# A change to a kernel

A Trainium2 kernel in raw Bass for eight cores. Each change is traced through the code before it is run; then its result is given, and at the end why.

## The inputs

From the reference program:

~~~python
kernel_name = 'mk_seq_preln_d1_jaxref_2048_5c7816'
def setup_inputs(seed: int = 0):
    np.random.seed(seed)
    _w = jnp.asarray
    def _L0_attn_setup():
        import jax, jax.numpy as jnp
        import numpy as np
        B, S, H = (2, 2048, 2048)
        NH, HD = (16, H // 16)
        WINDOW = 1024
        THETA = 10000.0
        EPS = 1e-06
        def rmsnorm(x, w):
            var = jnp.mean(jnp.square(x), axis=-1, keepdims=True)
            return x * jax.lax.rsqrt(var + EPS) * w
        def rope(x, cos, sin):
            d2 = x.shape[-1] // 2
            x1, x2 = (x[..., :d2], x[..., d2:])
            c = cos[None, :, None, :]
            s = sin[None, :, None, :]
            return jnp.concatenate([x1 * c - x2 * s, x2 * c + x1 * s], axis=-1)
        key = jax.random.key(seed)
        k1, k2, k3 = jax.random.split(key, 3)
        sc = 1.0 / np.sqrt(H)
        return {'hidden_states': jax.random.normal(k1, (B, S, H), dtype=jnp.float32), 'Wqkv': jax.random.normal(k2, (H, 3 * H), dtype=jnp.float32) * sc, 'q_norm_w': jnp.ones((H,), dtype=jnp.float32), 'k_norm_w': jnp.ones((H,), dtype=jnp.float32), 'Wo': jax.random.normal(k3, (H, H), dtype=jnp.float32) * sc}
    _L0_attn_in = _L0_attn_setup()
    def _L0_ffn_setup():
        import jax, jax.numpy as jnp
        import numpy as np
        def ternary_quantize(t, threshold, scale):
            return jnp.where(t > threshold, scale, jnp.where(t < -threshold, -scale, 0.0)).astype(t.dtype)
        key = jax.random.key(seed)
        k1, k2, k3 = jax.random.split(key, 3)
        B, S, D = (4, 4096, 2048)
        x = jax.random.normal(k1, (B, S, D), dtype=jnp.float32)
        weight = jax.random.normal(k2, (D, D), dtype=jnp.float32) * 0.02
        rram_variation = jax.random.normal(k3, (D, D), dtype=jnp.float32) * 0.05
        return {'x': x, 'weight': weight, 'rram_variation': rram_variation}
    _L0_ffn_in = _L0_ffn_setup()
    _d = {
        "L0_attn_hidden_states": _L0_attn_in["hidden_states"],
        "L0_attn_Wqkv": _L0_attn_in["Wqkv"],
        "L0_attn_q_norm_w": _L0_attn_in["q_norm_w"],
        "L0_attn_k_norm_w": _L0_attn_in["k_norm_w"],
        "L0_attn_Wo": _L0_attn_in["Wo"],
        "L0_ffn_weight": _L0_ffn_in["weight"],
        "L0_ffn_rram_variation": _L0_ffn_in["rram_variation"],
    }
    _x0 = _d["L0_attn_hidden_states"]
    _d["L0_attn_hidden_states"] = jax.random.normal(jax.random.fold_in(jax.random.key(seed), 1), (1, 8192, 2048), dtype=_x0.dtype)
    del _x0
    return _d
~~~

## The kernel

This version passes the check below. Parts that the changes do not touch are left out, as marked.

~~~python
import numpy as np
import ml_dtypes
import concourse.bass as bass
import concourse.mybir as mybir
from concourse.bass_utils import run_bass_kernel_spmd
F32 = mybir.dt.float32
BF16 = mybir.dt.bfloat16
AF = mybir.ActivationFunctionType
ALU = mybir.AluOpType
bfdt = ml_dtypes.bfloat16
NCORES = 8
S, D = 8192, 2048
NH = 16
NT = 16
NQ = 8
LN_EPS = 1e-5
RMS_EPS = 1e-6
THETA = 10000.0
NEG = -1e30
V0, Q0, K0, V1, V2, V3, END = 0, 16, 48, 112, 128, 144, 160
BLOCKS = ([(8, V0, Q0)] + [(c, Q0 + 8 * c, Q0 + 8 * (c + 1)) for c in range(4)]
          + [(4 + c, K0 + 16 * c, K0 + 16 * (c + 1)) for c in range(4)]
          + [(9, V1, V2), (10, V2, V3), (11, V3, END)])
HEADS = [12, 13, 14, 15, 0, 1, 2, 3, 4, 5, 6, 7, 8, 9, 10, 11]
POS = {h: p for p, h in enumerate(HEADS)}
VLAG = 1
NSTEP = NH * NQ
NPAIR = NSTEP // 2
NFF = 64
NFF_B = 44
NFF_K = 56
FF_LATE = {6: 56, 7: 57, 8: 58, 9: 59, 15: 60, 16: 61, 17: 62, 18: 63}
FF_AT = {}
ROPEQ_AT = {}
def plan():
# ... lines 36 to 41 left out
    for g in range(53, 96):
        if g not in ROPEQ_AT:
            slots += [g] * (2 if g == 64 else 1)
    slots += list(range(97, 109))
    assert len(slots) == NFF_K and sum(g < 96 for g in slots) == NFF_B
# ... lines 47 to 49 left out
def build_nc():
    nc = bass.Bass("TRN2", target_bir_lowering=False)
    x_d = nc.dram_tensor("x_all", [NT * 128, D], F32, kind="ExternalInput").ap()
    wqkv_d = nc.dram_tensor("wqkv", [12, 128, 8192], F32, kind="ExternalInput").ap()
    wo_d = nc.dram_tensor("wo", [4, 128, 8192], F32, kind="ExternalInput").ap()
    wfT_d = nc.dram_tensor("wfT", [4, 128, 8192], F32, kind="ExternalInput").ap()
    rrT_d = nc.dram_tensor("rrT", [4, 128, 8192], F32, kind="ExternalInput").ap()
    qkw_d = nc.dram_tensor("qkw", [128, 2 * NH], F32, kind="ExternalInput").ap()
    cos_d = nc.dram_tensor("cosT", [128, 2048], F32, kind="ExternalInput").ap()
    sin_d = nc.dram_tensor("sinT", [128, 2048], F32, kind="ExternalInput").ap()
    role_d = nc.dram_tensor("role", [1, 1], mybir.dt.int32, kind="ExternalInput").ap()
    mask_d = nc.dram_tensor("mask", [128, 1280], BF16, kind="ExternalInput").ap()
    y_d = nc.dram_tensor("y", [NQ * 128, D], F32, kind="ExternalOutput").ap()
    vhbm = nc.dram_tensor("vhbm", [3, 128, 8192], BF16, kind="Internal").ap()
    qhbm = nc.dram_tensor("qhbm", [NH, 128, 1024], BF16, kind="Internal").ap()
    ffhbm = nc.dram_tensor("ffhbm", [4, 128, 8192], BF16, kind="Internal").ap()
    ident_dram = nc.inline_tensor(np.eye(128, dtype=bfdt), name="ident_c")
    ones_dram = nc.inline_tensor(np.ones((128, 128), dtype=bfdt), name="ones_c")
    bias_np = np.tile(np.array([LN_EPS, RMS_EPS, 128.0 * RMS_EPS], dtype=np.float32)[None, :], (128, 1))
    bias_dram = nc.inline_tensor(bias_np, name="bias_c")
    def sb(name, shape, dtype):
        return nc.alloc_sbuf_tensor(name, shape, dtype).ap()
    RA = sb("RA", [128, 32768], BF16)
    RB = sb("RB", [128, 32768], BF16)
    RC = sb("RC", [128, 16384], BF16)
    RW = sb("RW", [128, 16384], BF16)
# ... lines 76 to 78 left out
    ident = sb("ident", [128, 128], BF16)
    ones = sb("ones", [128, 128], BF16)
    qkw = sb("qkw_s", [128, 2 * NH], F32)
    bias = sb("bias", [128, 3], F32)
    bnst = sb("bnst", [128, 48], F32)
    mv = sb("mv", [128, 4], F32)
    std = sb("std", [128, 2], F32)
    rs = sb("rs", [128, 2], F32)
    nmr = sb("nmr", [128, 2], F32)
    negm = sb("negm", [128, 8], F32)
    rowsum = sb("rowsum", [128, 8], F32)
    rinv = sb("rinv", [128, 8], F32)
    thr = sb("thr", [128, 4], F32)
    role = sb("role_s", [1, 1], mybir.dt.int32)
    ps = nc.alloc_psum_tensor("ps", [128, 4096], F32).ap()
    psb = ps.bitcast(BF16)
    nc.const_aps.register(F32, LN_EPS, bias[:, 0:1])
    nc.const_aps.register(F32, RMS_EPS, bias[:, 1:2])
    nc.const_aps.register(F32, 128.0 * RMS_EPS, bias[:, 2:3])
    RA32, RB32, RC32, RW32 = (r.bitcast(F32) for r in (RA, RB, RC, RW))
    stg32 = stg.bitcast(F32)
    def xslot(t):
        return RB32[:, 2048 * (t % 4):2048 * (t % 4 + 1)]
    def xln(t):
        return RB[:, 16384 + 2048 * (t % 2):16384 + 2048 * (t % 2 + 1)]
    def xlnT(d, tok, n):
        return RA[:, 2048 * d + tok:2048 * d + tok + n]
    def rows(region, width, off, stride, n, m):
        return bass.AP(region.tensor, off, [[width, 128], [stride, n], [1, m]])
    def bank(b):
        return ps[:, 512 * b:512 * (b + 1)]
    def bankb(b, n):
        return psb[:, 1024 * b:1024 * b + n]
    def vbank(g):
        return bank({END - 6: 5, END - 5: 6, END - 4: 5, END - 3: 6, END - 2: 7, END - 1: 7}.get(g, g % 3))
    def wslot(b):
        return RW[:, 8192 * (b % 2):8192 * (b % 2 + 1)]
    def kT(h, tok, n):
        return RB[:, 2048 * h + tok:2048 * h + tok + n]
    def qT(p, tok, n):
        return RC[:, 1024 * p + tok:1024 * p + tok + n]
    def vstg(n):
        return stg[:, 512 * (n % 4):512 * (n % 4 + 1)]
    QACC = [3, 4]
    KACC = [6, 7, 3, 4]
    ONESB = [5, 5, 5, 6, 7, 3]
# ... lines 125 to 133 left out
    def sqs(n):
        return sq[:, 512 * (n % 2):512 * (n % 2 + 1)]
    def fw(k):
        if k < NFF_B // 2:
            return RB32[:, 12288 + 1024 * (k % 2):12288 + 1024 * (k % 2 + 1)]
        return RC32[:, 4096 + 1024 * (k % 2):4096 + 1024 * (k % 2 + 1)]
    def fr(k):
        if k < NFF_B // 2:
            return RB32[:, 14336 + 1024 * (k % 2):14336 + 1024 * (k % 2 + 1)]
        return RC32[:, 6144 + 1024 * (k % 2):6144 + 1024 * (k % 2 + 1)]
    def fo(u):
        if u >= NFF_K:
            return stg[:, 2048 + 512 * (u % 4):2048 + 512 * (u % 4 + 1)]
        return stg[:, 512 * (u % 8):512 * (u % 8 + 1)]
    mask_first, mask_last, mask_all = RW[:, 0:128], RW[:, 128:256], RW[:, 256:1280]
    def sm(n):
        c = 640 + 1152 * (n % 2)
        return RW32[:, c:c + 1152]
    sqb = sq.bitcast(BF16)
    def place(n, l):
        if n % 2 == 0:
            return 8 if l == 4 else l - (l > 4)
        return 0 if l == 4 else l + (l < 4)
    def prob(n):
        if n % 7 == 2:
            return stg[:, 2560:3712]
        if n % 7 == 3:
            return sqb[:, 0:1152]
        o = (5888, 7040, 0, 0, 10752, 11904, 13056)[n % 7]
        return RW[:, o:o + 1152]
    def pT_place(m):
        return (stg, 4096, 0) if m % 2 == 0 else (RW, 16384, 8192)
    def pT_even(m):
        r, w, o = pT_place(m)
        return rows(r, w, o, 256, 8, 128)
    def pT_odd_words(m):
        r, w, o = pT_place(m)
        return rows(stg32 if w == 4096 else RW32, w // 2, (o + 384) // 2, 128, 8, 64)
    def pT_ninth_words(m):
        r, w, o = pT_place(m)
        return rows(stg32 if w == 4096 else RW32, w // 2, (o + 2048) // 2, 192, 2, 64)
    def pT_in(m, u):
        r, w, o = pT_place(m)
        c0, c1 = (0, 128) if u == 0 else (128, 256) if u == 9 else (0, 256)
        return r[:, o + 256 * u + c0:o + 256 * u + c1]
    VBASE = [0, 8192, 24576]
    def vtile(h, t):
        c, o = h // 4, 128 * (h % 4)
        if c == 3:
            return RC[:, 8192 + 512 * t + o:8192 + 512 * t + o + 128]
        return RA[:, VBASE[c] + 512 * t + o:VBASE[c] + 512 * t + o + 128]
    def scores(n):
        return ps[:, 0:1152] if n % 2 == 0 else ps[:, 1408:2560]
    WOB = [24576, 0, 8192, 16384]
    def x2(j, c0, n):
        return RA32[:, 2048 * j + c0:2048 * j + c0 + n]
    def xq(j):
        return stg[:, 2048 * (j % 2):2048 * (j % 2 + 1)]
    def ffw(c, d):
        if c < 2:
            return RW[:, 8192 * c + 512 * d:8192 * c + 512 * (d + 1)]
        return RB[:, 8192 * (c - 2) + 512 * d:8192 * (c - 2) + 512 * (d + 1)]
    def sem(name):
        return nc.alloc_semaphore(name)
    c_in = [sem(f"c_in{i}") for i in range(5)]
    x_in = [sem(f"x_in{i}") for i in range(4)]
    ln_bn, ln_aggr, ln_std, ln_rcp, ln_rs, ln_out = (sem(n) for n in ("ln_bn", "ln_aggr", "ln_std", "ln_rcp", "ln_rs", "ln_out"))
    xt6_pe, xt7_pe, xt6_out, xt7_out = (sem(n) for n in ("xt6_pe", "xt7_pe", "xt6_out", "xt7_out"))
    w_in = [[sem(f"w_in{s}{k}") for k in range(4)] for s in range(2)]
    pj_mm, pj_free = sem("pj_mm"), sem("pj_free")
    v0_spill = [sem(f"v0_spill{i}") for i in range(4)]
    v_spill = [sem(f"v_spill{i}") for i in range(4)]
    rms_acc, hl_out, ones_mm, rms_std, tab = (sem(n) for n in ("rms_acc", "hl_out", "ones_mm", "rms_std", "tab"))
    rms_ln = sem("rms_ln")
    qtab_in = [sem("qtab_in0"), sem("qtab_in1")]
# ... lines 209 to 222 left out
        sem(n) for n in ("even_pe", "odd_pe", "ninth_pe", "even_out", "odd_out", "ninth_out", "pv_mm", "o_out"))
# ... lines 224 to 227 left out
        sem(n) for n in ("wo_mm", "x2_out", "l2_bn", "l2_aggr", "l2_std", "l2_thr", "l2_gt", "xq_out"))
    ff_mm, y_res = sem("ff_mm"), sem("y_res")
    xq_T = [sem("xq_T0"), sem("xq_T1")]
    y_out = [sem("y_out0"), sem("y_out1")]
    with nc.Block() as block:
        @block.sync
        def _(e):
            e.dma_start(out=bias[:], in_=bias_dram.ap()).then_inc(c_in[0], 16)
            e.dma_start(out=role[:], in_=role_d).then_inc(c_in[4], 16)
            e.dma_start(out=xslot(0), in_=x_d[0:128, :]).then_inc(x_in[0], 16)
            e.dma_start(out=ident[:], in_=ident_dram.ap()).then_inc(c_in[1], 16)
            e.dma_start(out=xslot(1), in_=x_d[128:256, :]).then_inc(x_in[1], 16)
            e.dma_start(out=ones[:], in_=ones_dram.ap()).then_inc(c_in[2], 16)
            e.wait_ge(w_in[0][2], 16)
            for t in range(2, NT):
                if t == 4:
                    e.dma_start(out=qkw[:], in_=qkw_d).then_inc(c_in[3], 16)
                if t >= 4:
                    e.wait_ge(ln_out, t - 3)
                e.dma_start(out=xslot(t), in_=x_d[128 * t:128 * (t + 1), :]).then_inc(x_in[t % 4], 16)
            def ff_load(k):
                c, i = divmod(k, 8)
                if k >= 2:
                    e.wait_ge(ff_out, 2 * k - 2)
                e.dma_start(out=fw(k), in_=wfT_d[c][:, 1024 * i:1024 * (i + 1)]).then_inc(fw_in[k % 2], 16)
                e.dma_start(out=fr(k), in_=rrT_d[c][:, 1024 * i:1024 * (i + 1)]).then_inc(fr_in[k % 2], 16)
            e.wait_ge(pj_mm, Q0 + 2)
            ff_load(0)
            e.wait_ge(pj_mm, Q0 + 4)
            ff_load(1)
            for g in range(Q0, V1):
                if g == Q0 + 20:
                    e.dma_start(out=q_rawc, in_=cos_d[:, 1024:2048]).then_inc(qtab_in[0], 16)
                    e.dma_start(out=q_raws, in_=sin_d[:, 1024:2048]).then_inc(qtab_in[1], 16)
                for u in FF_AT.get(g, []):
                    if u % 2 and u // 2 + 2 < NFF_K // 2:
                        if u // 2 + 2 == NFF_B // 2:
                            e.wait_ge(q_spill[1], 16 * 8)
# ... lines 266 to 277 left out
            for g in range(V1, V3):
                c, t = 1 + (g - V1) // 16, g % 16
                if g < V1 + 4:
                    s = slice(512 * t, 512 * (t + 1))
                    e.dma_start(out=k_rawc[:, s], in_=cos_d[:, s]).then_inc(ktab_in[t], 16)
                    e.dma_start(out=k_raws[:, s], in_=sin_d[:, s]).then_inc(ktab_in[t], 16)
                e.wait_ge(pj_free, g + 1)
                e.dma_start(out=vhbm[c][:, 512 * t:512 * (t + 1)], in_=vstg(g)).then_inc(v_spill[g % 4], 16)
            e.wait_ge(pj_mm, V3)
            e.dma_start(out=RW[:, 0:1280], in_=mask_d).then_inc(mask_in, 16)
            e.wait_ge(k_rope, 32)
            e.dma_start(out=rows(RC, 16384, 4096, 1024, 4, 1024),
                        in_=bass.AP(qhbm.tensor, 4 * 131072, [[1024, 128], [131072, 4], [1, 1024]])).then_inc(q_back[0], 16)
            e.wait_ge(pj_mm, END)
            for i in range(4):
                e.wait_ge(v0_spill[i], 16 * 4)
                e.wait_ge(v_spill[i], 16 * 8)
            for c, n in ((0, 4), (1, 18)):
                e.wait_ge(pv_mm, n)
                e.dma_start(out=RA[:, VBASE[c]:VBASE[c] + 8192], in_=vhbm[c]).then_inc(v_back[c], 16)
            e.wait_ge(pv_mm, 32)
            e.dma_start(out=rows(RC, 16384, 8192, 1024, 8, 1024),
                        in_=bass.AP(qhbm.tensor, 8 * 131072, [[1024, 128], [131072, 8], [1, 1024]])).then_inc(q_back[1], 16)
            e.wait_ge(pv_mm, 48)
            e.dma_start(out=RA[:, VBASE[2]:VBASE[2] + 8192], in_=vhbm[2]).then_inc(v_back[2], 16)
            for j in (4, 5):
                e.dma_start(out=x2(j, 0, 2048), in_=x_d[1024 + 128 * j:1152 + 128 * j, :]).then_inc(xr_in[j], 16)
            for c, j0 in ((0, 0), (1, 2), (2, 6)):
                e.wait_ge(pv_mm, 64 + 32 * c)
                for j in (j0, j0 + 1):
                    e.dma_start(out=x2(j, 0, 2048), in_=x_d[1024 + 128 * j:1152 + 128 * j, :]).then_inc(xr_in[j], 16)
            for i in range(2):
                e.wait_ge(ff_spill[i], 16 * 7)
# ... lines 311 to 313 left out
            for j in range(NQ):
                e.wait_ge(xq_out, j + 1)
                e.dma_start_transpose(out=rows(RC, 16384, 128 * j, 1024, 16, 128), in_=xq(j)).then_inc(xq_T[j % 2], 16)
            e.wait_ge(wo_mm, 32)
            e.dma_start(out=RB[:, 0:8192], in_=ffhbm[2]).then_inc(ff_back[2], 16)
# ... lines 319 to 327 left out
        def _(e):
            def w_load(b):
                c, g0, g1 = BLOCKS[b]
                if b >= 2:
                    e.wait_ge(pj_mm, BLOCKS[b - 2][2] + (6 if b == 9 else 0))
                for k in range(4):
                    if b == 10 and k == 3:
                        e.wait_ge(tab, 12)
                        ffl_load(28)
                        ffl_load(29)
                    if (6 <= b <= 8 and k) or b == 10:
                        e.wait_ge(pj_mm, BLOCKS[b - 2][2] + 3 * k + (2 if b == 10 else 0))
                    e.dma_start(out=wslot(b)[:, 2048 * k:2048 * (k + 1)],
                                in_=wqkv_d[c][:, 2048 * k:2048 * (k + 1)]).then_inc(w_in[b % 2][k], 16)
            w_load(0)
            for t in range(NT):
                if t == 10:
                    e.wait_ge(ln_out, 13)
                    w_load(1)
                e.wait_ge(pj_free, t + 1)
                e.dma_start(out=vhbm[0][:, 512 * t:512 * (t + 1)], in_=vstg(t)).then_inc(v0_spill[t % 4], 16)
            def ffl_load(k):
                c, i = divmod(k, 8)
                e.dma_start(out=fw(k), in_=wfT_d[c][:, 1024 * i:1024 * (i + 1)]).then_inc(fwl_in[k % 2], 16)
                e.dma_start(out=fr(k), in_=rrT_d[c][:, 1024 * i:1024 * (i + 1)]).then_inc(frl_in[k % 2], 16)
            def ffl_store(q):
                e.wait_ge(ff_out, 4 * q + 4)
                e.dma_start(out=ffhbm[q // 4][:, 2048 * (q % 4):2048 * (q % 4 + 1)],
                            in_=stg[:, 2048:4096]).then_inc(ffl_spill[q % 2], 16)
            for b in range(2, 11):
                w_load(b)
            e.wait_ge(ff_out, 58)
            ffl_load(30)
            ffl_store(14)
            ffl_load(31)
            w_load(11)
            ffl_store(15)
            def wo_load(c, k):
                e.dma_start(out=RB[:, WOB[c] + 2048 * k:WOB[c] + 2048 * (k + 1)],
                            in_=wo_d[c][:, 2048 * k:2048 * (k + 1)]).then_inc(wo_in[c], 16)
            for n in range(NSTEP):
                e.wait_ge(p_rcp, n + 1)
                e.tensor_scalar(out=prob(n), in0=prob(n), scalar1=rinv[:, n % 8:n % 8 + 1], scalar2=1.0, op0=ALU.mult,
                                op1=ALU.mult).then_inc(p_out, 1)
                if n >= 36 and n % 32 in (4, 8, 12, 16):
                    c = n // 32 - 1
                    e.wait_ge(s_mm, 32 * (c + 1))
                    wo_load(c, n % 32 // 4 - 1)
                if n in (106, 114, 122):
                    k = (n - 106) // 8
                    e.wait_ge(s_mm, 8 * (13 + k))
                    wo_load(3, k)
            e.wait_ge(s_mm, NSTEP)
            wo_load(3, 3)
        @block.tensor
        def _(e):
            e.wait_ge(c_in[1], 16)
            def w_wait(b, k):
                e.wait_ge(w_in[b % 2][k], 16 * (b // 2 + 1))
            def bank_free(g):
                if g >= 3:
                    e.wait_ge(pj_free, g - 2)
            def v_group(b, g, t):
                if g < END - 6:
                    bank_free(g)
                elif g == END - 6:
                    e.wait_ge(rms_std, 6)
                elif g in (END - 4, END - 3):
                    e.wait_ge(pj_free, g - 1)
                elif g == END - 1:
                    e.wait_ge(pj_free, g)
                for d in range(16):
                    if t == 0 and d % 4 == 0:
                        w_wait(b, d // 4)
                    m = e.matmul(vbank(g), xlnT(d, 128 * t, 128), wslot(b)[:, 512 * d:512 * (d + 1)],
                                 start=(d == 0), stop=(d == 15))
                m.then_inc(pj_mm, 1)
            def qk_group(b, g, hh, tok, first):
                bank_free(g)
                for d in range(16):
                    if first and d % 4 == 0:
                        w_wait(b, d // 4)
                    m = e.matmul(bank(g % 3), wslot(b)[:, 512 * d + 128 * hh:512 * d + 128 * (hh + 1)],
                                 xlnT(d, tok, 512), start=(d == 0), stop=(d == 15))
                m.then_inc(pj_mm, 1)
            def sum_rows(n, hl):
                if n == 0:
                    e.wait_ge(c_in[2], 16)
                e.wait_ge(hl_out, 2 * (n + 1))
                if n in (1, 2):
                    e.wait_ge(rms_std, n)
                e.matmul(bank(ONESB[n]), ones[:], hl[0], start=True, stop=False)
                e.matmul(bank(ONESB[n]), ones[:], hl[1], start=False, stop=True).then_inc(ones_mm, 1)
            e.wait_ge(c_in[4], 16)
            has_halo = e.value_load(role[0:1, 0:1])
            def program(halo):
                for t in range(NT + VLAG):
                    if t < NT:
                        e.wait_ge(ln_out, t + 1)
                        for d in range(16):
                            if d == 0 and t >= 1:
                                e.wait_ge(xt6_out, t)
                            if d == 8 and t >= 1:
                                e.wait_ge(xt7_out, t)
                            m = e.transpose(psb[:, 6144 + 128 * d:6144 + 128 * (d + 1)], xln(t)[:, 128 * d:128 * (d + 1)], ident[:])
                            if d == 7:
                                m.then_inc(xt6_pe, 1)
                        m.then_inc(xt7_pe, 1)
                    if t >= VLAG:
                        e.wait_ge(xt6_out, t - VLAG + 1)
                        e.wait_ge(xt7_out, t - VLAG + 1)
                        v_group(0, t - VLAG, t - VLAG)
                for c in range(4):
                    for hh in range(4):
                        for g in range(2):
                            qk_group(1 + c, Q0 + 8 * c + 2 * hh + g, hh, 1024 + 512 * g, hh == 0 and g == 0)
                for c in range(4):
                    for hh in range(4):
                        for g in range(4):
                            n = K0 + 16 * c + 4 * hh + g
                            qk_group(5 + c, n, hh, 512 * g, hh == 0 and g == 0)
                            if n == 49:
                                sum_rows(0, q_hl[0:2])
                            if n == 51:
                                sum_rows(1, q_hl[2:4])
                for c in range(3):
                    for t in range(NT if c < 2 else NT - 4):
                        n = V1 + 16 * c + t
                        v_group(9 + c, n, t)
                        if n in (113, 114):
                            for g in (2 * (n - 113), 2 * (n - 113) + 1):
                                sum_rows(2 + g, k_hl[2 * g:2 * g + 2])
                def q_ap(n):
                    p, j = divmod(n, NQ)
                    return qT(p, 128 * j, 128)
# ... lines 463 to 477 left out
                def s_ready(n):
                    p, j = divmod(n, NQ)
                    if j == 0:
                        e.wait_ge(k_rope, 2 * (p + 1))
                    if n == 32:
                        e.wait_ge(q_back[0], 16)
                    if n == 64:
                        e.wait_ge(q_back[1], 16)
                def s_wide(n):
                    if n % 2:
                        s_ready(n)
                    if n % 2 == 0:
                        s_part(n, 0, 0, 4)
                        s_part(n, -128, 5, 9).then_inc(s_mm, 1)
                    else:
                        s_part(n, 1536, 0, 4)
                        s_part(n, 1408, 5, 9)
                def s_last(n):
                    if n % 2 == 0:
                        s_ready(n)
                        s_part(n, 512, 4, 5)
                    else:
                        s_part(n, 896, 4, 5).then_inc(s_mm, 1)
                e.wait_ge(mask_in, 16)
                e.wait_ge(pj_free, END - 6)
                def wo_part(n, p0, p1):
                    j, c = divmod(n, 4)
                    for p in range(p0, p1):
                        h = HEADS[p]
                        m = e.matmul(bank(n % 4), qT(p, 128 * j, 128), RB[:, WOB[c] + 512 * h:WOB[c] + 512 * (h + 1)],
                                     start=(p == 0), stop=(p == NH - 1))
                    if p1 == NH:
                        m.then_inc(wo_mm, 1)
# ... lines 511 to 524 left out
                def t_tile(col, n, l):
                    b = 128 * place(n, l)
                    return e.transpose(psb[:, col:col + 128], prob(n)[:, b:b + 128], ident[:])
                def t_even(m):
                    e.wait_ge(p_out, 2 * m + 1)
                    if m == 0:
                        e.wait_ge(pj_free, END - 3)
                    else:
                        e.wait_ge(ninth_out, m)
                    for l in range(8):
                        mm = t_tile(5120 + 128 * l, 2 * m, l)
                    mm.then_inc(even_pe, 1)
                def t_ninth(m):
                    e.wait_ge(p_out, 2 * m + 2)
                    e.wait_ge(even_out, m + 1)
                    t_tile(5120, 2 * m, 8)
                    t_tile(5248, 2 * m + 1, 8).then_inc(ninth_pe, 1)
                def t_odd(m):
                    if m == 0:
                        e.wait_ge(pj_free, END - 2)
                    else:
                        e.wait_ge(odd_out, m)
                    for l in range(8):
                        mm = t_tile(6144 + 128 * l, 2 * m + 1, l)
                    mm.then_inc(odd_pe, 1)
                def attention():
# ... lines 551 to 554 left out
                    for k in range(NPAIR + 4):
# ... lines 556 to 568 left out
                        if k >= 4:
                            if k == 4:
                                e.wait_ge(pj_free, END)
                            pv_part(k - 4)
                        if 0 <= k - 2 < NPAIR:
# ... lines 574 to 599 left out
                for c in range(4):
                    for j in range(NQ):
# ... lines 602 to 610 left out
                        for d in range(16):
                            m = e.matmul(bank((n + 4) % 8), qT(d, 128 * j, 128), ffw(c, d), start=(d == 0), stop=(d == 15))
                        m.then_inc(ff_mm, 1)
            with e.If(has_halo == 0):
# ... lines 615 to 618 left out
        def _(e):
            e.wait_ge(c_in[0], 16)
            def v_evac(g):
                e.wait_ge(pj_mm, g + 1)
                if g < Q0 and g >= 4:
                    e.wait_ge(v0_spill[g % 4], 16 * (g // 4))
                if g == V1:
                    e.wait_ge(ff_spill[0], 16 * 7)
                if V1 + 4 <= g < V3:
                    e.wait_ge(v_spill[g % 4], 16 * ((g - V1) // 4))
                dst = vstg(g) if g < V3 else RC[:, 8192 + 512 * (g - V3):8192 + 512 * (g - V3 + 1)]
                e.copy(dst, vbank(g)).then_inc(pj_free, 1)
            for t in range(NT + VLAG + 1):
                if t < NT:
                    e.wait_ge(ln_aggr, t + 1)
                    e.activation(out=std[:, t % 2:t % 2 + 1], in_=mv[:, 2 * (t % 2) + 1:2 * (t % 2) + 2], func=AF.Sqrt,
                                 bias=LN_EPS).then_inc(ln_std, 1)
                if 1 <= t <= NT:
                    e.wait_ge(xt7_pe, t)
                    e.copy(rows(RA, 32768, 2048 * 8 + 128 * (t - 1), 2048, 8, 128),
                           bankb(7, 1024)).then_inc(xt7_out, 1)
                if t < NT:
                    e.wait_ge(ln_rs, t + 1)
                    if t >= 2:
                        e.wait_ge(xt7_pe, t - 1)
                    e.activation(out=xln(t), in_=xslot(t), func=AF.Identity, scale=rs[:, t % 2:t % 2 + 1],
                                 bias=nmr[:, t % 2:t % 2 + 1]).then_inc(ln_out, 1)
                if t >= VLAG + 1:
                    v_evac(t - VLAG - 1)
            def rms_log(n, dst, scale, b):
                e.wait_ge(ones_mm, n + 1)
                e.activation(out=dst, in_=bank(ONESB[n]), func=AF.Ln, scale=scale, bias=b).then_inc(rms_ln, 1)
            def rms_root(n, dst):
                e.wait_ge(rms_ln, n + 1)
                e.activation(out=dst, in_=dst, func=AF.Exp, scale=-0.5).then_inc(rms_std, 1)
            e.wait_ge(c_in[3], 16)
            for g in range(Q0, V1):
                k = g - Q0
                if g < K0:
                    h, tg = k // 2, k % 2
                    dst, wcol = qT(POS[h], 512 * tg, 512), qkw[:, h:h + 1]
                else:
                    h, tg = (g - K0) // 4, (g - K0) % 4
                    dst, wcol = kT(h, 512 * tg, 512), qkw[:, NH + h:NH + h + 1]
                e.wait_ge(pj_mm, g + 1)
                if g == K0 + 32:
                    e.wait_ge(ones_mm, 2)
# ... lines 666 to 672 left out
                if k >= 2:
                    e.wait_ge(rms_acc, k - 1)
                e.activation(out=sqs(k), in_=bank(g % 3), func=AF.Square).then_inc(pj_free, 1)
                if g == 50:
                    rms_log(0, q_root[0], 1.0 / 16.0, 128.0 * RMS_EPS)
# ... lines 678 to 697 left out
            def p_part(i):
                e.wait_ge(s_max, i + 1)
                if i >= 7 and i % 2:
                    e.wait_ge(ninth_pe, (i - 7) // 2 + 1)
                elif i >= 7:
                    e.wait_ge(odd_pe, (i - 7) // 2 + 1)
                if i >= 8:
                    e.wait_ge(p_rcp, i - 7)
                e.activation(out=prob(i), in_=sm(i), func=AF.Exp, scale=-1.0, bias=negm[:, i % 8:i % 8 + 1],
                             accum_out=rowsum[:, i % 8:i % 8 + 1]).then_inc(p_exp, 1)
# ... lines 708 to 710 left out
            for k in range(NPAIR + 4):
# ... lines 712 to 716 left out
                if 0 <= m < NPAIR:
                    e.wait_ge(ninth_pe, m + 1)
                    if m >= 2:
                        e.wait_ge(pv_mm, 2 * m - 2)
                    e.copy(pT_ninth_words(m), ps[:, 2560:2688].rearrange("p (l c) -> p l c", l=2)).then_inc(ninth_out, 1)
                    e.wait_ge(odd_pe, m + 1)
                    e.copy(pT_odd_words(m), ps[:, 3072:3584].rearrange("p (l c) -> p l c", l=8)).then_inc(odd_out, 1)
                if k < NPAIR:
                    p_part(2 * k + 1)
                if k < 2:
                    v_evac(END - 3 + 2 * k)
                if k >= 5 and k % 2:
                    qd = (k - 5) // 2
                    e.wait_ge(pv_mm, 4 * qd + 4)
                    e.copy(qT(qd // 2, 512 * (qd % 2), 512), bank(7)).then_inc(o_out, 1)
            for j in range(NQ):
                e.wait_ge(l2_aggr, j + 1)
                e.activation(out=std[:, j % 2:j % 2 + 1], in_=mv[:, 2 * (j % 2) + 1:2 * (j % 2) + 2], func=AF.Sqrt,
                             bias=LN_EPS).then_inc(l2_std, 1)
        @block.vector
        def _(e):
            for t in range(NT + 1):
                if t < NT:
                    e.wait_ge(x_in[t % 4], 16 * (t // 4 + 1))
                    b0 = 24 * (t % 2)
                    for k in range(4):
                        e.bn_stats(out=bnst[:, b0 + 6 * k:b0 + 6 * (k + 1)],
                                   in_=xslot(t)[:, 512 * k:512 * (k + 1)]).then_inc(ln_bn, 1)
                    e.wait_ge(ln_bn, 4 * (t + 1))
                    if t >= 2:
                        e.wait_ge(ln_rs, t - 1)
                    e.bn_aggr(out=mv[:, 2 * (t % 2):2 * (t % 2) + 2], in_=bnst[:, b0:b0 + 24]).then_inc(ln_aggr, 1)
                if t >= 1:
                    e.wait_ge(xt6_pe, t)
                    e.tensor_copy(out=rows(RA, 32768, 128 * (t - 1), 2048, 8, 128), in_=bankb(6, 1024)).then_inc(xt6_out, 1)
                if t < NT:
                    r, m = rs[:, t % 2:t % 2 + 1], mv[:, 2 * (t % 2):2 * (t % 2) + 1]
                    e.wait_ge(ln_std, t + 1)
                    if t >= 2:
                        e.wait_ge(ln_out, t - 1)
                    e.reciprocal(r, std[:, t % 2:t % 2 + 1]).then_inc(ln_rcp, 1)
                    e.wait_ge(ln_rcp, t + 1)
                    e.scalar_tensor_tensor(nmr[:, t % 2:t % 2 + 1], m, -1.0, r, ALU.mult, ALU.mult).then_inc(ln_rs, 1)
            def ff_unit(u):
                k, c = u // 2, slice(512 * (u % 2), 512 * (u % 2 + 1))
                late = u >= NFF_K
                t = sq.bitcast(BF16) if late else tmp
                if late:
                    e.wait_ge(fwl_in[k % 2], 16 * ((u - NFF_K) // 4 + 1))
                else:
                    e.wait_ge(fw_in[k % 2], 16 * (k // 2 + 1))
                if u >= 1:
                    e.wait_ge(ff_out, u)
                e.tensor_single_scalar(t[:, 0:512], fw(k)[:, c], 0.2, ALU.is_gt).then_inc(ff_gt, 1)
                e.wait_ge(ff_gt, u + 1)
                e.scalar_tensor_tensor(t[:, 512:1024], fw(k)[:, c], -0.2, t[:, 0:512], ALU.is_lt, ALU.subtract).then_inc(ff_lt, 1)
                if late:
                    e.wait_ge(frl_in[k % 2], 16 * ((u - NFF_K) // 4 + 1))
                else:
                    e.wait_ge(fr_in[k % 2], 16 * (k // 2 + 1))
                e.wait_ge(ff_lt, u + 1)
                if u == 0:
                    for i in range(4):
                        e.wait_ge(v0_spill[i], 16 * 4)
                if u == NFF_K:
                    e.wait_ge(ff_spill[1], 16 * 7)
                elif u == NFF_K + 4:
                    e.wait_ge(ffl_spill[0], 16)
                elif u % 4 == 0 and u >= 8:
                    e.wait_ge(ff_spill[u // 4 % 2], 16 * (u // 8))
                e.scalar_tensor_tensor(fo(u), fr(k)[:, c], 1.0 / 0.6, t[:, 512:1024], ALU.mult, ALU.subtract).then_inc(ff_out, 1)
            def split(n, acc, hl):
                e.tensor_copy(out=hl[0], in_=bank(acc)).then_inc(hl_out, 1)
                e.wait_ge(hl_out, 2 * n + 1)
                e.tensor_sub(hl[1], bank(acc), hl[0]).then_inc(hl_out, 1)
            def tables(n, r, rawc, raws, cosr, sinr):
                e.wait_ge(rms_std, n + 1)
                e.tensor_mul(cosr, rawc, r).then_inc(tab, 1)
                e.tensor_mul(sinr, raws, r).then_inc(tab, 1)
            def rope(k, z, cosr, sinr, done):
                e.tensor_mul(tmp[64:128, :], z[0:64, :], sinr[0:64, :]).then_inc(rope_t, 1)
                e.tensor_mul(tmp[0:64, :], z[64:128, :], sinr[64:128, :]).then_inc(rope_t, 1)
                e.wait_ge(rope_t, 2 * k + 2)
                e.tensor_mul(z, z, cosr).then_inc(rope_m, 1)
                e.wait_ge(rope_m, k + 1)
                e.tensor_add(z, z, tmp[:]).then_inc(done, 1)
            nrope = nff = 0
            for g in range(Q0, V1):
                k = g - Q0
                acc = bank(QACC[k % 2]) if g < K0 else bank(KACC[(g - K0) % 4])
                if g == K0:
# ... lines 808 to 810 left out
                    e.wait_ge(hl_out, 4)
                e.wait_ge(pj_free, g + 1)
                if k < 2 or 0 <= g - K0 < 4:
                    e.tensor_copy(out=acc, in_=sqs(k)).then_inc(rms_acc, 1)
# ... lines 815 to 837 left out
            def k_table(n):
                c = slice(512 * n, 512 * (n + 1))
                e.wait_ge(ktab_in[n], 32)
                tables(2 + n, k_root[n], k_rawc[:, c], k_raws[:, c], k_cos[:, c], k_sin[:, c])
# ... lines 842 to 862 left out
            def s_part(i):
                e.wait_ge(s_mm, i + 1)
                if i >= 2:
                    e.wait_ge(p_exp, i - 1)
                e.tensor_scalar(out=sm(i), in0=scores(i), scalar1=-1.0, scalar2=None, op0=ALU.mult, op1=ALU.min,
                                accum_out=negm[:, i % 8:i % 8 + 1]).then_inc(s_max, 1)
            for i in range(4):
                e.wait_ge(v_spill[i], 16 * 8)
            for k in range(NPAIR + 3):
# ... lines 872 to 874 left out
                if m >= 0:
                    e.wait_ge(even_pe, m + 1)
                    if m >= 2:
                        e.wait_ge(pv_mm, 2 * m - 2)
                    e.tensor_copy(out=pT_even(m), in_=bankb(5, 1024).rearrange("p (l c) -> p l c", l=8)).then_inc(even_out, 1)
                if k < NPAIR:
                    s_part(2 * k + 1)
                n = 2 * k - 2
                if 0 <= n < NSTEP:
                    e.wait_ge(p_exp, n + 2)
                    if n >= 8:
                        e.wait_ge(p_out, n - 6)
                    e.reciprocal(rinv[:, n % 8:n % 8 + 2], rowsum[:, n % 8:n % 8 + 2]).then_inc(p_rcp, 2)
            for j in range(NQ):
                b0 = 24 * (j % 2)
                e.wait_ge(xr_in[j], 16)
                for c in range(4):
                    n = 4 * j + c
                    e.wait_ge(wo_mm, n + 1)
                    e.tensor_add(x2(j, 512 * c, 512), bank(n % 4), x2(j, 512 * c, 512)).then_inc(x2_out, 1)
                    e.wait_ge(x2_out, n + 1)
                    e.bn_stats(out=bnst[:, b0 + 6 * c:b0 + 6 * (c + 1)], in_=x2(j, 512 * c, 512)).then_inc(l2_bn, 1)
                mn, va = mv[:, 2 * (j % 2):2 * (j % 2) + 1], std[:, j % 2:j % 2 + 1]
                th, tl = thr[:, 2 * (j % 2):2 * (j % 2) + 1], thr[:, 2 * (j % 2) + 1:2 * (j % 2) + 2]
                e.wait_ge(l2_bn, 4 * (j + 1))
                e.bn_aggr(out=mv[:, 2 * (j % 2):2 * (j % 2) + 2], in_=bnst[:, b0:b0 + 24]).then_inc(l2_aggr, 1)
                e.wait_ge(l2_std, j + 1)
                e.wait_ge(l2_aggr, j + 1)
                e.scalar_tensor_tensor(th, va, 0.33, mn, ALU.mult, ALU.add).then_inc(l2_thr, 1)
                e.scalar_tensor_tensor(tl, va, -0.33, mn, ALU.mult, ALU.add).then_inc(l2_thr, 1)
                e.wait_ge(l2_thr, 2 * (j + 1))
                if j >= 1:
# ... lines 907 to 913 left out
            for n in range(32):
# ... lines 915 to 918 left out
                e.scalar_tensor_tensor(sq[:, 512 * (n % 2):512 * (n % 2 + 1)], bank((n + 4) % 8), -0.3, x2(j, 512 * c, 512),
                                       ALU.mult, ALU.add).then_inc(y_res, 1)
    return nc
_NC_CACHE = {}
def kernel(L0_attn_hidden_states, L0_attn_Wqkv, L0_attn_q_norm_w, L0_attn_k_norm_w,
           L0_attn_Wo, L0_ffn_weight, L0_ffn_rram_variation):
    X = np.ascontiguousarray(np.asarray(L0_attn_hidden_states, dtype=np.float32)
                             .reshape(S, D))
    def blocks(w):
        n = w.shape[1] // 512
        return np.ascontiguousarray(w.reshape(16, 128, n, 512).transpose(2, 1, 0, 3).reshape(n, 128, 8192))
# ... lines 930 to 935 left out
    qkw = np.ascontiguousarray(np.concatenate([qw.reshape(NH, 128).T, kw.reshape(NH, 128).T], axis=1))
# ... lines 937 to 970 left out
~~~

## The check

Each version is built for the chip and then run in the instruction-level simulator with its race detector on. The run must end, and the outputs must be finite and agree with the reference within bounds. A version can fail by a data race, a semaphore race, a deadlock, NaN or inf, wrong values, a read of memory that it has not written, or a refusal by the build. The simulator fills memory that was never written with NaN and refuses most reads of bytes that still belong to an earlier tile.

## Change 1, to the kernel above

~~~diff
--- before.py
+++ after.py
@@ -23,7 +23,11 @@
           + [(9, V1, V2), (10, V2, V3), (11, V3, END)])
 HEADS = [12, 13, 14, 15, 0, 1, 2, 3, 4, 5, 6, 7, 8, 9, 10, 11]
 POS = {h: p for p, h in enumerate(HEADS)}
-VLAG = 1
+V_ORDER = [("T", 0), (0, 0), (0, 1), ("T", 1), (1, 0), (1, 1), (0, 2), (1, 2), ("T", 2), (2, 0), (2, 1), (2, 2), (0, 3), (1, 3), (2, 3),
+           ("T", 3), ("V", 3), ("T", 4), ("V", 4), ("T", 5)]
+for _t in range(6, NT):
+    V_ORDER += [("T", _t), ("V", _t - 1)]
+V_ORDER += [("V", NT - 1)]
 NSTEP = NH * NQ
 NPAIR = NSTEP // 2
 NFF = 64
@@ -98,7 +102,8 @@
     RA32, RB32, RC32, RW32 = (r.bitcast(F32) for r in (RA, RB, RC, RW))
     stg32 = stg.bitcast(F32)
     def xslot(t):
-        return RB32[:, 2048 * (t % 4):2048 * (t % 4 + 1)]
+        o = (0, 2048, 4096, 6144, 10240, 12288, 14336)[t % 7]
+        return RB32[:, o:o + 2048]
     def xln(t):
         return RB[:, 16384 + 2048 * (t % 2):16384 + 2048 * (t % 2 + 1)]
     def xlnT(d, tok, n):
@@ -196,7 +201,8 @@
     def sem(name):
         return nc.alloc_semaphore(name)
     c_in = [sem(f"c_in{i}") for i in range(5)]
-    x_in = [sem(f"x_in{i}") for i in range(4)]
+    x0_in = [sem(f"x0_in{i}") for i in range(4)]
+    x_in = [sem(f"x_in{i}") for i in range(7)]
     ln_bn, ln_aggr, ln_std, ln_rcp, ln_rs, ln_out = (sem(n) for n in ("ln_bn", "ln_aggr", "ln_std", "ln_rcp", "ln_rs", "ln_out"))
     xt6_pe, xt7_pe, xt6_out, xt7_out = (sem(n) for n in ("xt6_pe", "xt7_pe", "xt6_out", "xt7_out"))
     w_in = [[sem(f"w_in{s}{k}") for k in range(4)] for s in range(2)]
@@ -234,17 +240,13 @@
         def _(e):
             e.dma_start(out=bias[:], in_=bias_dram.ap()).then_inc(c_in[0], 16)
             e.dma_start(out=role[:], in_=role_d).then_inc(c_in[4], 16)
-            e.dma_start(out=xslot(0), in_=x_d[0:128, :]).then_inc(x_in[0], 16)
             e.dma_start(out=ident[:], in_=ident_dram.ap()).then_inc(c_in[1], 16)
-            e.dma_start(out=xslot(1), in_=x_d[128:256, :]).then_inc(x_in[1], 16)
+            e.wait_ge(w_in[0][3], 16)
             e.dma_start(out=ones[:], in_=ones_dram.ap()).then_inc(c_in[2], 16)
-            e.wait_ge(w_in[0][2], 16)
-            for t in range(2, NT):
-                if t == 4:
-                    e.dma_start(out=qkw[:], in_=qkw_d).then_inc(c_in[3], 16)
-                if t >= 4:
-                    e.wait_ge(ln_out, t - 3)
-                e.dma_start(out=xslot(t), in_=x_d[128 * t:128 * (t + 1), :]).then_inc(x_in[t % 4], 16)
+            e.dma_start(out=qkw[:], in_=qkw_d).then_inc(c_in[3], 16)
+            for t in range(NT):
+                e.wait_ge(pj_free, t + 1)
+                e.dma_start(out=vhbm[0][:, 512 * t:512 * (t + 1)], in_=vstg(t)).then_inc(v0_spill[t % 4], 16)
             def ff_load(k):
                 c, i = divmod(k, 8)
                 if k >= 2:
@@ -339,13 +341,20 @@
                         e.wait_ge(pj_mm, BLOCKS[b - 2][2] + 3 * k + (2 if b == 10 else 0))
                     e.dma_start(out=wslot(b)[:, 2048 * k:2048 * (k + 1)],
                                 in_=wqkv_d[c][:, 2048 * k:2048 * (k + 1)]).then_inc(w_in[b % 2][k], 16)
-            w_load(0)
-            for t in range(NT):
-                if t == 10:
-                    e.wait_ge(ln_out, 13)
-                    w_load(1)
-                e.wait_ge(pj_free, t + 1)
-                e.dma_start(out=vhbm[0][:, 512 * t:512 * (t + 1)], in_=vstg(t)).then_inc(v0_spill[t % 4], 16)
+            def x_load(t):
+                if t >= 7:
+                    e.wait_ge(ln_out, t - 6)
+                e.dma_start(out=xslot(t), in_=x_d[128 * t:128 * (t + 1), :]).then_inc(x_in[t % 7], 16)
+            for k in range(4):
+                e.dma_start(out=xslot(0)[:, 512 * k:512 * (k + 1)],
+                            in_=x_d[0:128, 512 * k:512 * (k + 1)]).then_inc(x0_in[k], 16)
+            for k in range(4):
+                e.dma_start(out=wslot(0)[:, 2048 * k:2048 * (k + 1)],
+                            in_=wqkv_d[8][:, 2048 * k:2048 * (k + 1)]).then_inc(w_in[0][k], 16)
+                x_load(k + 1)
+            for t in range(5, NT):
+                x_load(t)
+            w_load(1)
             def ffl_load(k):
                 c, i = divmod(k, 8)
                 e.dma_start(out=fw(k), in_=wfT_d[c][:, 1024 * i:1024 * (i + 1)]).then_inc(fwl_in[k % 2], 16)
@@ -381,13 +390,15 @@
             wo_load(3, 3)
         @block.tensor
         def _(e):
-            e.wait_ge(c_in[1], 16)
             def w_wait(b, k):
                 e.wait_ge(w_in[b % 2][k], 16 * (b // 2 + 1))
             def bank_free(g):
                 if g >= 3:
                     e.wait_ge(pj_free, g - 2)
             def v_group(b, g, t):
+                if b == 0:
+                    e.wait_ge(xt6_out, g + 1)
+                    e.wait_ge(xt7_out, g + 1)
                 if g < END - 6:
                     bank_free(g)
                 elif g == END - 6:
@@ -402,6 +413,28 @@
                     m = e.matmul(vbank(g), xlnT(d, 128 * t, 128), wslot(b)[:, 512 * d:512 * (d + 1)],
                                  start=(d == 0), stop=(d == 15))
                 m.then_inc(pj_mm, 1)
+            def x_transpose(i):
+                e.wait_ge(ln_out, i + 1)
+                for d in range(16):
+                    if d == 0 and i >= 1:
+                        e.wait_ge(xt6_out, i)
+                    if d == 8 and i >= 1:
+                        e.wait_ge(xt7_out, i)
+                    m = e.transpose(psb[:, 6144 + 128 * d:6144 + 128 * (d + 1)], xln(i)[:, 128 * d:128 * (d + 1)], ident[:])
+                    if d == 7:
+                        m.then_inc(xt6_pe, 1)
+                m.then_inc(xt7_pe, 1)
+            def v_quarter(i, k):
+                if k == 0:
+                    e.wait_ge(xt6_out, i + 1)
+                if k == 2:
+                    e.wait_ge(xt7_out, i + 1)
+                w_wait(0, k)
+                for d in range(4 * k, 4 * k + 4):
+                    m = e.matmul(bank(i), xlnT(d, 128 * i, 128), wslot(0)[:, 512 * d:512 * (d + 1)],
+                                 start=(d == 0), stop=(d == 15))
+                if k == 3:
+                    m.then_inc(pj_mm, 1)
             def qk_group(b, g, hh, tok, first):
                 bank_free(g)
                 for d in range(16):
@@ -421,22 +454,14 @@
             e.wait_ge(c_in[4], 16)
             has_halo = e.value_load(role[0:1, 0:1])
             def program(halo):
-                for t in range(NT + VLAG):
-                    if t < NT:
-                        e.wait_ge(ln_out, t + 1)
-                        for d in range(16):
-                            if d == 0 and t >= 1:
-                                e.wait_ge(xt6_out, t)
-                            if d == 8 and t >= 1:
-                                e.wait_ge(xt7_out, t)
-                            m = e.transpose(psb[:, 6144 + 128 * d:6144 + 128 * (d + 1)], xln(t)[:, 128 * d:128 * (d + 1)], ident[:])
-                            if d == 7:
-                                m.then_inc(xt6_pe, 1)
-                        m.then_inc(xt7_pe, 1)
-                    if t >= VLAG:
-                        e.wait_ge(xt6_out, t - VLAG + 1)
-                        e.wait_ge(xt7_out, t - VLAG + 1)
-                        v_group(0, t - VLAG, t - VLAG)
+                e.wait_ge(c_in[1], 16)
+                for what, t in V_ORDER:
+                    if what == "T":
+                        x_transpose(t)
+                    elif what == "V":
+                        v_group(0, t, t)
+                    else:
+                        v_quarter(what, t)
                 for c in range(4):
                     for hh in range(4):
                         for g in range(2):
@@ -628,23 +653,31 @@
                     e.wait_ge(v_spill[g % 4], 16 * ((g - V1) // 4))
                 dst = vstg(g) if g < V3 else RC[:, 8192 + 512 * (g - V3):8192 + 512 * (g - V3 + 1)]
                 e.copy(dst, vbank(g)).then_inc(pj_free, 1)
-            for t in range(NT + VLAG + 1):
-                if t < NT:
-                    e.wait_ge(ln_aggr, t + 1)
-                    e.activation(out=std[:, t % 2:t % 2 + 1], in_=mv[:, 2 * (t % 2) + 1:2 * (t % 2) + 2], func=AF.Sqrt,
-                                 bias=LN_EPS).then_inc(ln_std, 1)
-                if 1 <= t <= NT:
-                    e.wait_ge(xt7_pe, t)
-                    e.copy(rows(RA, 32768, 2048 * 8 + 128 * (t - 1), 2048, 8, 128),
-                           bankb(7, 1024)).then_inc(xt7_out, 1)
-                if t < NT:
-                    e.wait_ge(ln_rs, t + 1)
-                    if t >= 2:
-                        e.wait_ge(xt7_pe, t - 1)
-                    e.activation(out=xln(t), in_=xslot(t), func=AF.Identity, scale=rs[:, t % 2:t % 2 + 1],
-                                 bias=nmr[:, t % 2:t % 2 + 1]).then_inc(ln_out, 1)
-                if t >= VLAG + 1:
-                    v_evac(t - VLAG - 1)
+            def ln_root(i):
+                e.wait_ge(ln_aggr, i + 1)
+                e.activation(out=std[:, i % 2:i % 2 + 1], in_=mv[:, 2 * (i % 2) + 1:2 * (i % 2) + 2], func=AF.Sqrt,
+                             bias=LN_EPS).then_inc(ln_std, 1)
+            def ln_apply(i):
+                e.wait_ge(ln_rs, i + 1)
+                if i >= 2:
+                    e.wait_ge(xt7_pe, i - 1)
+                e.activation(out=xln(i), in_=xslot(i), func=AF.Identity, scale=rs[:, i % 2:i % 2 + 1],
+                             bias=nmr[:, i % 2:i % 2 + 1]).then_inc(ln_out, 1)
+            def xt7_evac(i):
+                e.wait_ge(xt7_pe, i + 1)
+                e.copy(rows(RA, 32768, 2048 * 8 + 128 * i, 2048, 8, 128), bankb(7, 1024)).then_inc(xt7_out, 1)
+            for i in range(NT):
+                if 1 <= i <= 4:
+                    xt7_evac(i - 1)
+                ln_root(i)
+                if i >= 5:
+                    xt7_evac(i - 1)
+                ln_apply(i)
+                for g in {3: (0, 1), 4: (2,)}.get(i, (i - 3,) if i >= 6 else ()):
+                    v_evac(g)
+            xt7_evac(NT - 1)
+            for g in range(NT - 3, NT):
+                v_evac(g)
             def rms_log(n, dst, scale, b):
                 e.wait_ge(ones_mm, n + 1)
                 e.activation(out=dst, in_=bank(ONESB[n]), func=AF.Ln, scale=scale, bias=b).then_inc(rms_ln, 1)
@@ -735,28 +768,38 @@
                              bias=LN_EPS).then_inc(l2_std, 1)
         @block.vector
         def _(e):
-            for t in range(NT + 1):
-                if t < NT:
-                    e.wait_ge(x_in[t % 4], 16 * (t // 4 + 1))
-                    b0 = 24 * (t % 2)
-                    for k in range(4):
-                        e.bn_stats(out=bnst[:, b0 + 6 * k:b0 + 6 * (k + 1)],
-                                   in_=xslot(t)[:, 512 * k:512 * (k + 1)]).then_inc(ln_bn, 1)
-                    e.wait_ge(ln_bn, 4 * (t + 1))
-                    if t >= 2:
-                        e.wait_ge(ln_rs, t - 1)
-                    e.bn_aggr(out=mv[:, 2 * (t % 2):2 * (t % 2) + 2], in_=bnst[:, b0:b0 + 24]).then_inc(ln_aggr, 1)
-                if t >= 1:
-                    e.wait_ge(xt6_pe, t)
-                    e.tensor_copy(out=rows(RA, 32768, 128 * (t - 1), 2048, 8, 128), in_=bankb(6, 1024)).then_inc(xt6_out, 1)
-                if t < NT:
-                    r, m = rs[:, t % 2:t % 2 + 1], mv[:, 2 * (t % 2):2 * (t % 2) + 1]
-                    e.wait_ge(ln_std, t + 1)
-                    if t >= 2:
-                        e.wait_ge(ln_out, t - 1)
-                    e.reciprocal(r, std[:, t % 2:t % 2 + 1]).then_inc(ln_rcp, 1)
-                    e.wait_ge(ln_rcp, t + 1)
-                    e.scalar_tensor_tensor(nmr[:, t % 2:t % 2 + 1], m, -1.0, r, ALU.mult, ALU.mult).then_inc(ln_rs, 1)
+            def ln_stats(i):
+                b0 = 24 * (i % 2)
+                if i >= 1:
+                    e.wait_ge(x_in[i % 7], 16 * (i // 7 + (i % 7 > 0)))
+                for k in range(4):
+                    if i == 0:
+                        e.wait_ge(x0_in[k], 16)
+                    e.bn_stats(out=bnst[:, b0 + 6 * k:b0 + 6 * (k + 1)],
+                               in_=xslot(i)[:, 512 * k:512 * (k + 1)]).then_inc(ln_bn, 1)
+                e.wait_ge(ln_bn, 4 * (i + 1))
+                if i >= 2:
+                    e.wait_ge(ln_rs, i - 1)
+                e.bn_aggr(out=mv[:, 2 * (i % 2):2 * (i % 2) + 2], in_=bnst[:, b0:b0 + 24]).then_inc(ln_aggr, 1)
+            def ln_scales(i):
+                r, m = rs[:, i % 2:i % 2 + 1], mv[:, 2 * (i % 2):2 * (i % 2) + 1]
+                e.wait_ge(ln_std, i + 1)
+                if i >= 2:
+                    e.wait_ge(ln_out, i - 1)
+                e.reciprocal(r, std[:, i % 2:i % 2 + 1]).then_inc(ln_rcp, 1)
+                e.wait_ge(ln_rcp, i + 1)
+                e.scalar_tensor_tensor(nmr[:, i % 2:i % 2 + 1], m, -1.0, r, ALU.mult, ALU.mult).then_inc(ln_rs, 1)
+            def xt6_evac(i):
+                e.wait_ge(xt6_pe, i + 1)
+                e.tensor_copy(out=rows(RA, 32768, 128 * i, 2048, 8, 128), in_=bankb(6, 1024)).then_inc(xt6_out, 1)
+            for i in range(NT):
+                if 1 <= i <= 4:
+                    xt6_evac(i - 1)
+                ln_stats(i)
+                if i >= 5:
+                    xt6_evac(i - 1)
+                ln_scales(i)
+            xt6_evac(NT - 1)
             def ff_unit(u):
                 k, c = u // 2, slice(512 * (u % 2), 512 * (u % 2 + 1))
                 late = u >= NFF_K
~~~

### Trace

1. Hunks in order.
 - `VLAG` goes. `V_ORDER` gives the tensor engine's order for block 0.
 - `xslot` goes from 4 to 7 slots in RB32.
 - Semaphores `x0_in[4]` are new, and `x_in` grows from 4 to 7.
 - Sync: x loads leave. `w_in[0][3]` is waited on, `ones` and `qkw` are loaded, and the vhbm[0] stores arrive.
 - GpSimd: x0 in quarters, block-0 weights interleaved with x loads, then `w_load(1)`. The vhbm[0] stores leave.
 - Tensor: the `c_in[1]` wait moves into `program`. `x_transpose` and `v_quarter` are new, and `v_group` gains waits.
 - Scalar: `ln_root`, `ln_apply`, `xt7_evac`, with a new order of `v_evac`.
 - Vector: `ln_stats`, `ln_scales`, `xt6_evac`, reordered.

2. Slot addresses. RB32 has 16384 fp32 columns. The slots start at 0, 2048, 4096, 6144, 10240, 12288, 14336; the last ends at 16384. `xln` is bf16 16384..20480, which is fp32 8192..10240, exactly the gap. No slot overlaps it or another slot.

3. Do slots 5 and 6 meet `fw(0)` (12288) and `fr(0)` (14336)? `ff_load(0)` follows `e.wait_ge(pj_mm, Q0 + 2)`, so pj_mm is 18. The tensor engine reaches that only after every `x_transpose`, the last of which waited `ln_out` 16. All x loads, statistics and normalizations are then complete. Writes of kT and loads into the regions defined in left-out lines follow the same point: the `q_rawc` load, for instance, comes after pj_mm 20 on that queue.

4. Slot reuse. `x_load(7)` waits `ln_out` 1 and overwrites slot 0; `x_load(15)` waits `ln_out` 9 and overwrites slot 1, last held by x 8. `ln_out` i+1 follows `ln_rs` i+1, which follows `ln_bn` 4(i+1), so both the vector and the scalar reads have ended.

5. Counts of `x_in`, from `16 * (i // 7 + (i % 7 > 0))`. i=1 gives 16; i=6 gives 16; i=7 gives 16, the first increment of `x_in[0]`, because x 0 uses `x0_in`; i=8 gives 32; i=14 gives 32; i=15 gives 48, the third on `x_in[1]`. Each matches the loads issued. Can two loads on one semaphore be in flight? The second waits on a `ln_out` that follows the vector wait for the first, so no. This also meets the Trainium skill's DMA page warning about two transfers sharing a semaphore.

6. x0 quarters: each 512-column `bn_stats` of i=0 waits its own `x0_in[k]` at 16. Scalar reads the whole slot after `ln_rs` 1, after all four. No load of x changes dtype; the casting weight loads stay on GpSimd, and the vhbm[0] stores are BF16 to BF16, so sync may issue them.

7. Sync waits `w_in[0][3]` at 16, while `w_load(2)` later increments the same semaphore. Can that second increment come before the sync wait? `w_load(2)` waits pj_mm 16. Group 15 needs `pj_free` 13, that is `v_evac(12)`, which waits `v0_spill[0]` at 48. Those stores are issued by sync after its wait. The order therefore holds through the stores. Block 0's weights are incremented once per quarter before that, and the quarters' repeated waits at 16 all precede pj_mm 16.

8. `w_load(1)` has no pj_mm wait since b < 2. It fills RW 8192..16384 for the first time, on `w_in[1]`; block 0 reads only the lower half. Its old `ln_out` 13 wait protected no bytes. `w_load(2)` overwrites the lower half after pj_mm 16, the last read of block 0.

9. vhbm[0] stores: sync waits `pj_free` t+1, stores `vstg(t)`, increments `v0_spill[t % 4]`. `v_evac(4)` waits `v0_spill[0]` at 16 and `v_evac(12)` at 48. The later readers of those semaphores, at `u == 0` and before `v_back`, still see 64 each. GpSimd no longer waits `pj_free`, but its next write is `w_load(2)`, covered above.

10. Tensor order: T0, (0,0), (0,1), T1, (1,0), (1,1), (0,2), (1,2), T2, (2,0..2), (0,3), (1,3), (2,3), T3, V3, T4, V4, T5, T6, V5, T7, V6, ... T15, V14, V15. Every quarter and every group 3..15 occurs once. pj_mm becomes 1, 2, 3 in group order. Three accumulation groups are open together, in banks 0, 1, 2. The Trainium skill's PSUM page limits a first matmul's clear to its own 2 KiB bank, so they do not disturb each other; the transposes between them go to banks 6 and 7.

11. Reads of `xlnT`: quarters 0 and 1 use d 0..7 after `xt6_out` i+1; quarter 2 waits `xt7_out` i+1 and quarter 3 follows it. `v_group` waits both at g+1. Transpose i waits `xt6_out` i before bank 6 and `xt7_out` i before bank 7, so evacuation and rewrite do not collide. Bank 0 is rewritten by V3 after `pj_free` 1.

12. Does the start deadlock? Scalar: root 0, apply 0; xt7 evac 0, root 1, apply 1; evac 1, root 2, apply 2; evac 2, root 3, apply 3, `v_evac` 0 and 1. T0 needs only apply 0. Evac 0 needs T0. T1 needs `ln_out` 2 and both outputs at 1. Apply 2 needs `xt7_pe` 1, apply 3 needs 2. `v_evac(0)` needs (0,3), which precedes T3 and needs weights and `xt7_out` of tiles 0..2: evac 2 is ahead of `v_evac(0)` in scalar's order. No cycle.

13. Middle and end. i=4: evac 3 needs T3, which has `ln_out` 4; then root 4, apply 4, `v_evac(2)`. i=5: vector runs stats 5, xt6 evac 4, scales 5; scalar runs root 5, xt7 evac 4, apply 5. T4 needed only `ln_out` 5, so both evacs proceed; V4 needs `pj_free` 2. T6 needs `ln_out` 7; scalar then does `v_evac(3)` on pj_mm 4, complete since V3. V5 needs `pj_free` 3, V6 needs 4, supplied at the end of i=6. At i=15 `v_evac(12)` needs V12, ahead of T14. V15 needs `pj_free` 13, given there. The tail is xt7 evac 15, then `v_evac` 13, 14, 15. `x_load` waits only on earlier `ln_out`; nothing waits back.

14. Two-slot statistics. `bn_aggr(i)` waits `ln_rs` i-1, after std(i-2) and the two reads of mv(i-2). `bn_stats(i)` rewrites bnst slot i%2 after `ln_scales(i-1)` waited `ln_std` i, which implies `bn_aggr(i-1)` and thus i-2 completed. `ln_root(i)` follows `ln_aggr` i+1, hence the reciprocal of i-2. rs and nmr wait `ln_out` i-1. `xln(i)` waits `xt7_pe` i-1, the end of transpose i-2.

15. Constants: `ident` is waited for at `c_in[1]` as the first statement of `program`, before T0, in whichever branch runs. `ones` and `qkw` have their old waits in `sum_rows` and before scalar's Q loop; sync's chain depends only on GpSimd weights. Seven extra semaphores are a small growth, though the total cannot be formed.

16. Weighing: no fault found. The riskiest access is the ff load into RB32 12288 and above, now shared with x slots; it closes with `e.wait_ge(pj_mm, Q0 + 2)`. The riskiest semaphore, sync on `w_in[0][3]`, closes through `v0_spill`. The left-out lines keep a small doubt. The forecast is a pass.

Verdict before the run: it passes the check (chance of passing: 90 in 100).

### Result

The version passed the check. It also gave the right result on a Trainium2 chip.

## Why change 1 passed

A near version failed with a data race:

~~~text
RaceCondition: Single-core race (core 0)
READ(RB) without proper synchronization with prior op WRITE(RB) that updates x_in0 to 16, but this READ only waited on x_in0 >= 0. The prior op is SDMA packets on SWDGE queue 0 (qPoolDynamic) engines 0,1,2,3,4,5,6,7,8,9,10,11,12,13,14,15 (#14 on engine 0).
Prior Instruction I-436 :  PL DMACopy out=[dt.float32@RB_set:[[16384, 128], [1, 2048]]] in=[dt.float32@x_all_set+1835008:[[2048, 128], [1, 2048]]] queue=qPoolDynamic mode=Copy oob_is_err=True cce_op=AluOpType.bypass single_packet=False ant_dge_precooked=False  update:S[x_in0]+=16
[cut]
~~~

From that version to this one:

~~~diff
--- before.py
+++ after.py
@@ -772,5 +772,5 @@
                 b0 = 24 * (i % 2)
                 if i >= 1:
-                    e.wait_ge(x_in[i % 7], 16 * ((i - (i % 7 == 0)) // 7 + (i % 7 > 0)))
+                    e.wait_ge(x_in[i % 7], 16 * (i // 7 + (i % 7 > 0)))
                 for k in range(4):
                     if i == 0:
~~~

The weak point is the count on `x_in[0]`. Tile 0 arrives on the four `x0_in` semaphores, so `x_in[0]` gets its first increment from tile 7 and its second from tile 14. The other six slots start with a load on their own `x_in`.

`e.wait_ge(x_in[i % 7], 16 * (i // 7 + (i % 7 > 0)))` handles both cases: 16 at i=7 and 32 at i=14 for slot 0, while slot 1 waits for 16, 32 and 48 at i=1, 8 and 15.

The near version subtracted one from `i` whenever `i % 7 == 0`. At i=7 that gives (7 - 1) // 7 + 0 = 0, which is the message's `x_in0 >= 0`. The prior write starts at element 1835008 = 7 × 128 × 2048 of `x_all`, so it is tile 7, landing at offset 0 of RB. The unprotected read is likely the first `bn_stats` of tile 7; the message as printed does not name it. At i=14 the near version would wait for 16 instead of 32, a point its run does not show. For every other tile the two expressions agree.

The deciding rule, from the Trainium skill's DMA page, is that only the full increment shows that the data landed. Which count belongs to which tile comes from the code.

The trace in hindsight. The forecast was right. Step 5 decided it: "i=7 gives 16, the first increment of `x_in[0]`, because x 0 uses `x0_in`" is the exact point where the near version broke, and its 16, 32 and 48 recount correctly. One sentence of step 13 is too narrow: "T4 needed only `ln_out` 5" leaves out that `x_transpose(4)` also waits `xt6_out` 4 and `xt7_out` 4. Evac 3 gives both at the start of i=4 on vector and scalar, so the absence of a deadlock still holds. Step 16 put the riskiest access elsewhere, at the ff load, though step 5 had already closed the real one. The pass ends the doubt that step 16 left about the omitted lines, for the simulator; the chip result is separate evidence that the output was right.

To carry over. When the first load of a rotating buffer is moved to other semaphores, recompute the wait count for the slot that lost it on every later visit, here i=7 and i=14, against the increments that the loads really issue.
